# A change to a kernel

A Trainium2 kernel in raw Bass. Each change is traced through the code before it is run; then its result is given, and at the end why.

## The inputs

The reference program's inputs, by name, type and shape:

~~~text
x: float32 [2, 1024, 256]
ctx_1024: float32 [2, 154, 256]
g_xattn: float32 [4]
g_ffn: float32 [4]
L0_xattn_Wq: float32 [256, 256]
L0_xattn_Wk: float32 [256, 256]
L0_xattn_Wv: float32 [256, 256]
L0_xattn_gru_wih: float32 [768, 256]
L0_xattn_gru_whh: float32 [768, 256]
L0_xattn_gru_bih: float32 [768]
L0_xattn_gru_bhh: float32 [768]
L0_xattn_slot_norm_w: float32 [256]
L0_xattn_input_norm_w: float32 [256]
L0_ffn_packed_weight: int32 [16384]
L0_ffn_weight_scale: float32 [1]
L0_ffn_bias: float32 [256]
L1_xattn_wq: float32 [256, 256]
L1_xattn_bq: float32 [256]
L1_xattn_wk: float32 [256, 256]
L1_xattn_bk: float32 [256]
L1_xattn_wv: float32 [256, 256]
L1_xattn_bv: float32 [256]
L1_xattn_wo: float32 [256, 256]
L1_xattn_bo: float32 [256]
L1_ffn_weight: float32 [256, 256]
L1_ffn_aux_weight1: float32 [256, 256]
L1_ffn_aux_weight2: float32 [256, 256]
L1_ffn_bias: float32 [256]
L2_xattn_Wq: float32 [256, 256]
L2_xattn_bq: float32 [256]
L2_xattn_Wk: float32 [256, 256]
L2_xattn_bk: float32 [256]
L2_xattn_Wv: float32 [256, 256]
L2_xattn_bv: float32 [256]
L2_xattn_Wo: float32 [256, 256]
L2_xattn_bo: float32 [256]
L2_ffn_Wr: float32 [8, 256]
L2_ffn_br: float32 [8]
L2_ffn_W1: float32 [8, 1024, 256]
L2_ffn_b1: float32 [8, 1024]
L2_ffn_W2: float32 [8, 256, 1024]
L2_ffn_b2: float32 [8, 256]
L3_xattn_Wq: float32 [256, 256]
L3_xattn_bq: float32 [256]
L3_xattn_Wk: float32 [256, 256]
L3_xattn_bk: float32 [256]
L3_xattn_Wv: float32 [256, 256]
L3_xattn_bv: float32 [256]
L3_ffn_router_w: float32 [32, 256]
L3_ffn_router_bias: float32 [32]
L3_ffn_gate_w: float32 [32, 128, 256]
L3_ffn_up_w: float32 [32, 128, 256]
L3_ffn_down_w: float32 [32, 256, 128]
L3_ffn_sgate_w: float32 [512, 256]
L3_ffn_sup_w: float32 [512, 256]
L3_ffn_sdown_w: float32 [256, 512]
~~~

## The kernel

This version passes the check below. Parts that the changes do not touch are left out, as marked.

~~~python
import itertools
from contextlib import ExitStack
import concourse.bass as bass
from concourse import mybir
F32 = mybir.dt.float32
BF16 = mybir.dt.bfloat16
I32 = mybir.dt.int32
U32 = mybir.dt.uint32
ALU = mybir.AluOpType
ACT = mybir.ActivationFunctionType
AX = mybir.AxisListType
P = 128
B, S, D, M = 2, 1024, 256, 154
C = D // P
T = B * S // P
GT = 4
GN = GT * P
G = T // GT
# ... lines 19 to 25 left out
E4, K4, F4 = 32, 4, 128
NT4 = K4 * T + E4
NQ = NT4 // 4
REGION = T
SPARE = E4 * REGION
EX = 12
DX = D + EX
D5 = D + 4
FS = K4 * F4
E2, F2 = 8, 1024
NT2 = T + E2 - 1
# ... lines 37 to 41 left out
    def __init__(self, eng, sem, per_turn=0, turn=0):
        self.eng, self.sem, self.n = eng, sem, 0
# ... lines 44 to 53 left out
        self.sem, self.base, n = sem, {}, 0
# ... lines 55 to 57 left out
    def at(self, stage, n):
        return self.sem, self.base[stage] + n
class Alternate:
    def __init__(self, even, odd):
        self.series = even, odd
    def of(self, stage):
        return self.series[stage % 2].sem
    def at(self, stage, n):
        return self.series[stage % 2].at(stage, n)
def weight(ap):
    return ap.rearrange("(c p) n -> p c n", p=P)
def build(nc, d, out, last_stage):
    ctx = ExitStack()
    with ctx:
        def sb(name, shape, dt=F32):
            return ctx.enter_context(nc.sbuf_tensor(name, shape, dt))
        def sem(name):
            return ctx.enter_context(nc.semaphore(name))
        def series(name, totals):
            return Series(sem(name), totals)
        psum = ctx.enter_context(nc.psum_tensor("psum", [P, 8, 512], F32))
        bank = [psum[:, i] for i in range(8)]
        x_tok = sb("x_tok", [P, T, D])
# ... lines 81 to 92 left out
        xn = sb("xn", [P, G, GT, DX])
# ... lines 94 to 104 left out
        nwt = sb("nwt", [P, 2, 3, T])
        hT = carve(C * T * P).rearrange("p (c n) -> p c n", c=C)
# ... lines 107 to 137 left out
        rms16 = small[:, 0:T]
# ... lines 139 to 205 left out
        hact = xn[:].rearrange("p g t d -> p (g t d)")[:, 2048:4096].rearrange("p (u n) -> p u n", u=2)
        gathered5 = side[:, 0:T * D].rearrange("p (k d) -> p k d", d=D)
# ... lines 208 to 222 left out
        GU = arena[:, GU0:GU0 + E4 * C * 2 * F4].rearrange("p (e c n) -> p e c n", e=E4, c=C)
        DW = arena[:, DOWN0:DOWN0 + E4 * D].rearrange("p (e n) -> p e n", e=E4)
# ... lines 225 to 234 left out
        xn_flat = xn[:].rearrange("p g t d -> p (g t d)")
# ... lines 236 to 241 left out
        gathered7 = arena[:, GU0:GU0 + T * K4 * D].rearrange("p (t k d) -> p t k d", t=T, k=K4)
        before = sb("before", [P, P], BF16)
# ... lines 244 to 249 left out
        for s_, E_, K_, NT_, region in ((5, E2, 1, NT2, xq[:].rearrange("p u n -> p (u n)").bitcast(F32)),
                                      (7, E4, K4, NT4, arena[:, TAIL:TAIL + 2172])):
# ... lines 252 to 256 left out
            TT = T if s_ == 5 else GT
            route[s_] = dict(
# ... lines 259 to 265 left out
                earlier=part((T + 1) * E_ // 2, BF16).rearrange("p (t e) -> p t e", t=T + 1),
                place=part(TT * E_).rearrange("p (t e) -> p t e", t=TT),
                picked=(part(T * E_).rearrange("p (t e) -> p t e", t=T) if s_ == 5 else
                        part(GT * 2 * E4).rearrange("p (t k e) -> p t k e", t=GT, k=2)),
                slot=part(T * K_).rearrange("p (t k) -> p t k", k=K_),
                slot_i=part(T * K_, I32).rearrange("p (t k) -> p t k", k=K_),
# ... lines 272 to 343 left out
            yield ("rests", n, 0)
            yield ("values", n, 0)
            yield from most()
            yield ("values", n, 1)
            yield from most()
            if n + 2 >= G:
                yield from ahead("normalise", 4, n + 2 - G)
            yield ("weigh", n, 2)
            yield from most()
            yield ("untangle", n, 0)
            yield from most()
            yield from ahead("turn", n + 2, 0)
            yield from most()
            yield ("untangle", n, 1)
            yield from ahead("turn", n + 2, 1)
            yield from most()
            yield from token("normalise", 3, tri)
            yield from itertools.islice(second, 1)
            yield ("weigh", n, 3)
            yield from most()
            yield from ahead("query", n + 2, 0)
            yield from most()
            yield from token("tri_turn", tri, 0)
            yield from token("tri_turn", tri, 1)
            yield from most()
            yield ("rests", n, 2)
            yield ("values", n, 2)
            yield from most()
            yield ("values", n, 3)
            yield from ahead("query", n + 2, 1)
            yield ("untangle", n, 2)
            yield from token("tri", tri, 0)
            yield from token("tri", tri, 1)
            if n + 1 < SLOTS:
                yield ("shift", n + 1)
            yield ("untangle", n, 3)
        ring, emptied_by = {}, []
        for op in flow():
            if op[0] in ("turn", "query", "values", "untangle", "back", "project", "shift", "tri_turn", "tri", "second"):
                ring[op] = len(emptied_by)
                emptied_by.append("vector" if op[0] in ("untangle", "project", "tri") else "scalar")
        weighed_at = {(n, r): 5 * n + k for n in range(SLOTS) for k, r in enumerate((4, 0, 1, 2, 3))}
        x_loaded = [sem(f"x_loaded{b}") for b in range(B)]
        ctx_loaded = sem("ctx_loaded")
        gains_loaded = sem("gains_loaded")
        w0_loaded = sem("w0_loaded")
        unpacked_ready = sem("unpacked_ready")
        out_stored = sem("out_stored")
        w1_loaded = sem("w1_loaded")
        rows_loaded = sem("rows_loaded")
        w3_loaded = sem("w3_loaded")
        wmha_loaded = [sem(f"wmha_loaded{l}") for l in range(2)]
        rows_ready = sem("rows_ready")
        row_added = series("row_added", {s: G for s in (1, 2, 4, 6)})
        tern_ready = sem("tern_ready")
        xq_ready = sem("xq_ready")
        masks_made = sem("masks_made")
        project_ready = series("project_ready", {1: G})
        tri_folded = sem("tri_folded")
        tri_copied = sem("tri_copied")
        tri_tanh = sem("tri_tanh")
        ctx_made = sem("ctx_made")
        ctx_evicted = sem("ctx_evicted")
        context_done = sem("context_done")
        cvec_ready = series("cvec_ready", {l: 1 for l in range(2)})
        ring_filled = sem("ring_filled")
        ring_emptied = {k: sem(f"ring_emptied_{k}") for k in ("scalar", "vector")}
        most_done, most_found = sem("most_done"), sem("most_found")
        weigh_done, weighed = sem("weigh_done"), sem("weighed")
        neg_split = sem("neg_split")
        rows_summed = sem("rows_summed")
        ln_ready = {s: sem(f"ln_ready{s}") for s in (1, 2, 3, 4, 6, 7)}
        route_consts = sem("route_consts")
        zeroed = sem("zeroed")
        w5_loaded = sem("w5_loaded")
        expert5_loaded = sem("expert5_loaded")
        w1_tile = [sem(f"w1_tile{u}") for u in range(2)]
        logits_done, logits_read, hot_ready = (series(k, {s: G for s in (5, 7)}) for k in ("logits_done", "logits_read", "hot_ready"))
        earlier_ready = series("earlier_ready", {5: T, 7: T + 1})
        ranks_done, slots_ready = (series(k, {5: 1, 7: G}) for k in ("ranks_done", "slots_ready"))
# ... lines 424 to 430 stand in the diff
        chosen = series("chosen_ready", {5: NT2, 7: 4 * NQ})
        chosen_ready = chosen.sem
        in_turned, inT_ready = (series(k, {5: NT2, 7: 2 * NQ}) for k in ("in_turned", "inT_ready"))
        hidden_done = series("hidden_done", {5: 2 * NT2, 7: NQ})
        out_done, out_ready = (series(k, {5: NT2, 7: NQ}) for k in ("out_done", "out_ready"))
        hidden_turned = series("hidden_turned", {7: NQ})
        h_act = sem("h_act")
        extras5_ready, rowid5_made = (sem(k) for k in ("extras5_ready", "rowid5_made"))
        gathered_in = [series(f"gathered_in{g}", {s: 16 for s in (5, 7)}) for g in range(G)]
        (shares_shifted, shares_exp, shared_hid, shared_done, shared_added, shared_down, shared_tanh, qtanh_ready,
         qgate_ready, qhid_ready, qhidT_ready, w7_loaded) = (
            sem(k) for k in ("shares_shifted", "shares_exp", "shared_hid", "shared_done", "shared_added", "shared_down",
                             "shared_tanh", "qtanh_ready", "qgate_ready", "qhid_ready", "qhidT_ready", "w7_loaded"))
        ws_loaded = sem("ws_loaded")
        wr7_loaded = sem("wr7_loaded")
        sent = [series(f"sent{u}", {5: 16 * ((NT2 + 1 - u) // 2), 7: 16 * 4 * NQ // 2}) for u in range(2)]
        w6_loaded, max_found, max_turned, max_diag, max_spread, w6_rounded, kp_done, kp_ready, ctx6_done, ctx6_ready = (
            sem(k) for k in ("w6_loaded", "max_found", "max_turned", "max_diag", "max_spread", "w6_rounded", "kp_done",
                             "kp_ready", "ctx6_done", "ctx6_ready"))
        scored6, scores_read6, max_ready6, exp_ready6, turned6, main_copied6, rest_copied6, pv_done6 = (
            sem(k) for k in ("scored6", "scores_read6", "max_ready6", "exp_ready6", "turned6", "main_copied6",
                             "rest_copied6", "pv_done6"))
        consts_made = sem("consts_made")
        gains_ready = sem("gains_ready")
        dve_step = sem("dve_step")
        xn_ready = Alternate(series("xn_ready_even", {s: G for s in (0, 2, 4, 6)}), series("xn_ready_odd", {s: G for s in (1, 3, 5, 7)}))
        turned = series("turned", {0: G * C, 1: G, 5: G * C, 6: 2 * G * C})
        xnT_ready = series("xnT_ready", {0: G * C, 1: G, 5: G * C, 6: 2 * G * C})
        late_turns = {turn: i for i, turn in enumerate(((6, 0), (6, 1), (6, 2), (7, 0), (6, 3), (7, 1), (7, 2), (7, 3)))}
        h_ready = sem("h_ready")
        c_sq = sem("c_sq")
        c_rms = sem("c_rms")
        c_kv_copied = sem("c_kv_copied")
        context_summed = series("context_summed", {"squares": 1, "kv": 4, "kq": C, "vw": 4})
        context_copied = series("context_copied", {"gained": C, "kq": C, "vw": 4})
        sq_ready = sem("sq_ready")
        ms_ready = sem("ms_ready")
        diag_ready = sem("diag_ready")
        spread_ready = sem("spread_ready")
        spread_copied = sem("spread_copied")
        scores_ready = sem("scores_ready")
        scores_scaled = sem("scores_scaled")
        max_ready = sem("max_ready")
        sinv_spread = sem("sinv_spread")
        exp_ready = sem("exp_ready")
        sinv_ready = sem("sinv_ready")
        vws_ready = sem("vws_ready")
        attn_ready = sem("attn_ready")
        gate_done = {k: sem(f"gate_{k}_done") for k in ("hn", "r", "z", "xn")}
        gate_read = {k: sem(f"gate_{k}_read") for k in ("hn", "r", "z", "xn")}
        cand_ready = sem("cand_ready")
        slotsT_ready = sem("slotsT_ready")
        x_done = Alternate(series("x_done_even", {s: G for s in (0, 2, 4, 6)}), series("x_done_odd", {s: G for s in (1, 3, 5, 7)}))
        xs5 = nc.dram_tensor("xs5", (NT2 * P, D5), F32, kind="Internal").ap()
        ys5 = nc.dram_tensor("ys5", (1 + T * P + NT2 * P, D), F32, kind="Internal").ap()
        xs7 = nc.dram_tensor("xs7", ((SPARE + 1) * P, DX), F32, kind="Internal").ap()
        ys7 = nc.dram_tensor("ys7", (1 + T * P * K4 + NT4 * P, D), F32, kind="Internal").ap()
        block = ctx.enter_context(nc.Block())
        def route_constants_gpsimd(pool):
            pool.memset(zeros[:], 0.0).then_inc(route_consts, 1)
            pool.memset(ones_bf[:], 1.0).then_inc(route_consts, 1)
            pool.iota(iota_e[:], [[1, 32]], base=0, channel_multiplier=0,
                      allow_small_or_imprecise_dtypes=True).then_inc(route_consts, 1)
            pool.iota(iota_n[:], [[1, 96]], base=0, channel_multiplier=0,
                      allow_small_or_imprecise_dtypes=True).then_inc(route_consts, 1)
            pool.wait_ge(route_consts, 2)
            pool.affine_select(before[:], ones_bf[:], [[1, P]], ALU.is_gt, 0.0, base=0,
                               channel_multiplier=-1).then_inc(route_consts, 1)
            pool.affine_select(upto[:, 0], ones_bf[:, 0:32], [[1, 32]], ALU.is_gt, 0.0, base=0,
                               channel_multiplier=-1).then_inc(route_consts, 1)
            pool.affine_select(upto[:, 1], ones_bf[:, 0:32], [[1, 32]], ALU.is_ge, 0.0, base=0,
                               channel_multiplier=-1).then_inc(route_consts, 1)
        def place(s, g):
            return xnT7[g] if s == 7 else xnT[:, g % 2]
        def late_bank(s, g):
            return 6 if (s, g) == (7, G - 1) else 0
        def turn_late(pe, s, g):
            i, b = late_turns[s, g], late_bank(s, g)
            pe.wait_ge(*xn_ready.at(s, g + 1))
            for c in range(C):
                if b == 0 and i:
                    pe.wait_ge(*xnT_ready.at(6, (i - 1) * C + c + 1))
                for t in range(GT):
                    ins = pe.transpose(bank[b + c][:, t * P:(t + 1) * P], xn[:, g, t, c * P:(c + 1) * P], ident[:])
# ... lines 515 to 529 left out
        def ranks_tensor(pe, g):
# ... lines 531 to 533 left out
            if g == G - 1:
                pe.matmul(bank[5][0:E4, 128:129], r["earlier"][:, T], ones_bf[:, 0:1], start=True, stop=True)
# ... lines 536 to 551 left out
        def hot_vector(dve, ch, g):
# ... lines 553 to 567 left out
            dve.tensor_tensor(r["share"], r["top"][:, :, 0:K4], r["top"][:, :, 0:1].broadcast_to([P, GT, K4]),
                              ALU.subtract).then_inc(shares_shifted, 1)
            ch.settle()
            ch.step(dve.tensor_copy(r["index_f"], r["index"][:, :, 0:K4]))
# ... lines 572 to 574 left out
            ch.step(dve.tensor_tensor(r["hot"].rearrange("p t k e -> p (t k) e"),
                                      iota_e[:].unsqueeze(1).broadcast_to([P, GT * K4, E4]),
                                      r["index_f"].rearrange("p t k -> p (t k)").unsqueeze(2).broadcast_to([P, GT * K4, E4]),
# ... lines 578 to 587 left out
        def slots_vector(dve, ch, g):
# ... lines 589 to 596 left out
            ch.step(dve.tensor_tensor(xn[:, g, :, D + K4:D + 2 * K4], r["share"],
                                      r["total"].unsqueeze(2).broadcast_to([P, GT, K4]), ALU.mult))
# ... lines 599 to 602 left out
            for k in range(0, K4, 2):
# ... lines 604 to 609 left out
            ch.step(dve.tensor_copy(xn[:, g, :, D:D + K4], slot))
# ... lines 611 to 646 left out
        def route_tensor(pe, s, wr, wr_loaded, free):
# ... lines 648 to 662 left out
            pe.wait_ge(*earlier_ready.at(s, T))
            pe.wait_ge(*hot_ready.at(s, G))
            for n in range(T):
# ... lines 666 to 670 left out
            pe.matmul(bank[5][0:E, 0:1], r["earlier"][:, T], ones_bf[:, 0:1], start=True, stop=True).then_inc(count_done.sem, 1)
# ... lines 672 to 679 left out
            for g in range(G):
                if g >= 2:
                    act.wait_ge(*logits_done.at(s, g - 1))
                copy_turned(act, s, g, place(s, g))
        def route_vector(dve, ch, s, br):
            r = route[s]
            E, K, NT = r["E"], r["K"], r["NT"]
            dve.wait_ge(route_consts, 7)
            for g in range(G):
                ts_ = slice(g * GT, (g + 1) * GT)
                dve.wait_ge(*logits_done.at(s, g + 1))
                dve.tensor_tensor(r["logits"][:, ts_], bank[2 + g % 2][:, 0:GT * E].rearrange("p (t e) -> p t e", t=GT),
                                  br.unsqueeze(1).broadcast_to([P, GT, E]), ALU.add).then_inc(logits_read.sem, 1)
                dve.wait_ge(*logits_read.at(s, g + 1))
                for n in range(g * GT, (g + 1) * GT):
                    ch.step(dve.max(r["top"][:, n], r["logits"][:, n]))
                ch.settle()
                for n in range(g * GT, (g + 1) * GT):
                    ch.step(dve.max_index(r["index"][:, n], r["top"][:, n], r["logits"][:, n]))
                ch.settle()
                ch.step(dve.tensor_copy(r["index_f"][:, ts_], r["index"][:, ts_, 0:K]))
                ch.settle()
                ins = dve.tensor_tensor(r["hot"][:, ts_].rearrange("p t k e -> p (t k) e"),
                                        iota_e[:, 0:E].unsqueeze(1).broadcast_to([P, GT * K, E]),
                                        r["index_f"][:, ts_].rearrange("p t k -> p (t k)").unsqueeze(2).broadcast_to([P, GT * K, E]),
                                        ALU.is_equal)
                ch.step(ins)
                ch.settle()
                with nc.allow_low_precision(reason="sums of zeros and ones"):
                    dve.tensor_reduce(r["any_hot"][:, ts_], r["hot"][:, ts_].rearrange("p t k e -> p t e k"), AX.X,
                                      ALU.add).then_inc(hot_ready.sem, 1)
                for n in range(g * GT, (g + 1) * GT):
                    dve.wait_ge(*hot_ready.at(s, g + 1))
                    if n:
                        dve.wait_ge(*earlier_ready.at(s, n))
                        ins = dve.tensor_tensor(r["earlier"][:, n + 1], r["earlier"][:, n], r["any_hot"][:, n], ALU.add)
                    else:
                        ins = dve.tensor_copy(r["earlier"][:, 1], r["any_hot"][:, 0])
                    ins.then_inc(earlier_ready.sem, 1)
            dve.wait_ge(*count_done.at(s, 1))
            ch.step(dve.tensor_scalar(r["count_i"][0:E, 0:1], bank[5][0:E, 0:1], P - 1.0, None, ALU.add))
            ch.settle()
            ch.step(dve.tensor_scalar(r["count_i"][0:E, 1:2], r["count_i"][0:E, 0:1], 7, None, ALU.arith_shift_right))
            ch.settle()
            ch.step(dve.tensor_copy(r["count"][0:E, 0:1], r["count_i"][0:E, 1:2]))
            ch.settle()
            dve.tensor_scalar(r["tiles_b"][0:E], ones[0:E], r["count"][0:E, 0:1], None, ALU.mult).then_inc(tiles_ready.sem, 1)
            dve.wait_ge(*start_done.at(s, 1))
            ch.step(dve.tensor_copy(r["start"][:, 0:E], bank[6][:, 0:E]))
            ch.step(dve.tensor_copy(r["count"][0:E, 1:2], bank[6][0:E, E:E + 1]))
            ch.settle()
            dve.tensor_scalar(r["passed"][0:E, 0:NT], iota_n[0:E, 0:NT], r["count"][0:E, 1:2], None,
                              ALU.is_ge).then_inc(passed_ready.sem, 1)
            dve.wait_ge(*ranks_done.at(s, 1))
            ch.step(dve.scalar_tensor_tensor(r["place"], r["start"][:, 0:E].unsqueeze(1).broadcast_to([P, T, E]), float(P),
                                             bank[4][:, 0:T * E].rearrange("p (t e) -> p t e", t=T), ALU.mult, ALU.add))
            ch.settle()
            for k in range(K):
                ch.step(dve.tensor_tensor(r["picked"], r["hot"][:, :, k], r["place"], ALU.mult))
                ch.settle()
                ch.step(dve.tensor_reduce(r["slot"][:, :, k], r["picked"], AX.X, ALU.add))
                ch.settle()
            if s == 5:
                extras = xn[:].rearrange("p g t d -> p (g t) d")[:, :, D:D + 1]
                dve.tensor_copy(extras, r["slot"]).then_inc(extras5_ready, 1)
            dve.tensor_copy(r["slot_i"], r["slot"]).then_inc(slots_ready.sem, 1)
            dve.wait_ge(*expert_done.at(s, 1))
            ch.step(dve.tensor_scalar(r["expert_f"][0:1], bank[7][0:1, 0:NT], float(E - 1), None, ALU.min))
            ch.settle()
            dve.tensor_copy(r["expert"][0:1], r["expert_f"][0:1]).then_inc(expert_ready.sem, 1)
        def scatter_gpsimd(pool):
            pool.wait_ge(*slots_ready.at(5, 1))
            pool.wait_ge(zeroed, ZEROINGS * 16)
            pool.wait_ge(extras5_ready, 2)
            for n in range(T):
                pool.indirect_dma_start(xs5, bass.IndirectOffsetOnAxis(route[5]["slot_i"][:, n, 0:1].bitcast(U32), 0),
                                        xn[:, n // GT, n % GT, 0:D5], None).then_inc(scattered.sem, 16)
        def scatter7_gpsimd(pool, g):
            pool.wait_ge(*slots_ready.at(7, g + 1))
            for t in range(GT):
# ... lines 760 to 768 stand in the diff
            g, h = k // 4, k % 4
            if k == 0:
                pe.wait_ge(ws_loaded, 3 * 16)
                pe.wait_ge(scores_read6, 2 * G)
            elif k == 1:
                pe.wait_ge(*xnT_ready.at(6, late_turns[7, G - 1] * C))
            else:
                pe.wait_ge(shared_hid, k - 1)
            for b, w in zip(shared_banks(k), (sgate, sup)):
                for c in range(C):
                    ins = pe.matmul(bank[b], w[:, c, h * P:(h + 1) * P], place(7, g)[:, c],
                                    start=(c == 0), stop=(c == C - 1))
            ins.then_inc(shared_done, 1)
        def shared_down_tensor(pe, g):
            pe.wait_ge(shared_hid, 4 * (g + 1))
            for t in range(GT):
                if g and t % 2 == 0:
                    pe.wait_ge(shared_added, 2 * (g - 1) + t // 2 + 1)
                for h in range(4):
                    ins = pe.matmul(bank[6 + t // 2][:, (t % 2) * D:(t % 2 + 1) * D], hshared[:, h, t * P:(t + 1) * P],
                                    sdown[:, h], start=(h == 0), stop=(h == 3))
                if t % 2:
                    ins.then_inc(shared_down, 1)
        def shared_tensor(pe, first, last):
            for k in range(first, last):
                shared_hidden(pe, k)
                if k % 4 == 0 and k // 4 and k > first:
                    shared_down_tensor(pe, k // 4 - 1)
            shared_down_tensor(pe, last // 4 - 1)
        def share_scalar(act, g):
            act.wait_ge(shares_shifted, g + 1)
            act.activation(route[7]["share"], route[7]["share"], ACT.Exp).then_inc(shares_exp, 1)
        def shared_tanh_scalar(act, k):
            act.wait_ge(shared_done, k + 1)
            act.activation(tanh_s[:, k % 2], bank[shared_banks(k)[0]], ACT.Tanh, scale=0.5).then_inc(shared_tanh, 1)
        def shared_gate_vector(dve, ch, k):
            g, h = k // 4, k % 4
            gate, up = (bank[b] for b in shared_banks(k))
            dve.wait_ge(shared_tanh, k + 1)
            ch.step(dve.scalar_tensor_tensor(tanh_s[:, k % 2], tanh_s[:, k % 2], 1.0, gate, ALU.add, ALU.mult))
            if h == 0 and g:
                dve.wait_ge(shared_down, 2 * g)
            ch.settle()
            dve.scalar_tensor_tensor(hshared[:, h], tanh_s[:, k % 2], 0.5, up, ALU.mult, ALU.mult).then_inc(shared_hid, 1)
        def shared_add_vector(dve, g):
            for half in range(2):
                dve.wait_ge(shared_down, 2 * g + half + 1)
                t0 = g * GT + 2 * half
                xs = x_tok[:, t0:t0 + 2].rearrange("p t d -> p (t d)")
                dve.scalar_tensor_tensor(xs, bank[6 + half], gain(7), xs, ALU.mult, ALU.add).then_inc(shared_added, 1)
        def shared_vector(dve, ch, first, last):
            for k in range(first, last):
                shared_gate_vector(dve, ch, k)
                if k % 4 == 0 and k // 4 and k > first:
                    shared_add_vector(dve, k // 4 - 1)
            shared_add_vector(dve, last // 4 - 1)
        def quads_sync(sp):
            def load(q, u):
                for t in range(4):
# ... lines 828 to 838 stand in the diff
                load(q + 2, u)
            with sp.Fori(0, NQ // 2 - 1) as j:
                step(2 * j, 0)
                step(2 * j + 1, 1)
            for u in range(2):
                sp.wait_ge(*sent[u].at(7, NQ // 2 * 64))
            for g in range(G):
                sp.dma_start(gathered7[:, g * GT:(g + 1) * GT],
                             ys7[1 + g * GN * K4:1 + (g + 1) * GN * K4].rearrange("(t p k) d -> p t k d", p=P, k=K4)
                             ).then_inc(gathered_in[g].sem, 16)
        def quads_tensor(pe):
            ex = route[7]["expert"]
            def experts_of(q):
                word = pe.value_load(ex[0:1, bass.ds(q, 1)], min_val=0, max_val=E4 ** 4 - 1)
                return [(word >> (5 * t)) & (E4 - 1) for t in range(4)]
            def turn_in(u, turn):
                pe.wait_ge(*in_loaded[u].at(7, 64 * turn + 64))
                for c in range(C):
                    for t in range(4):
                        ins = pe.transpose(bank[c][:, t * P:(t + 1) * P], qin[:, u, t, c * P:(c + 1) * P], ident[:])
                    ins.then_inc(in_turned.sem, 1)
            def hidden(q, u, experts):
                pe.wait_ge(*inT_ready.at(7, 2 * q + 2))
                for t, e in enumerate(experts):
                    for c in range(C):
                        ins = pe.matmul(bank[2 + t // 2][:, (t % 2) * 2 * F4:(t % 2 + 1) * 2 * F4],
                                        qinT[:, u, c, t * P:(t + 1) * P],
                                        arena[:, bass.ds(e * (C * 2 * F4) + (GU0 + c * 2 * F4), 2 * F4)],
                                        start=(c == 0), stop=(c == C - 1))
                ins.then_inc(hidden_done.sem, 1)
            def turn_hidden(q, u):
                pe.wait_ge(qhid_ready, q + 1)
                for t in range(4):
                    ins = pe.transpose(bank[4][:, t * P:(t + 1) * P], qhid[:, u, t], ident[:])
                ins.then_inc(hidden_turned.sem, 1)
            def output(q, u, experts, first=False):
                if not first:
                    pe.wait_ge(*out_ready.at(7, q))
                pe.wait_ge(qhidT_ready, q + 1)
                for t, e in enumerate(experts):
                    ins = pe.matmul(bank[6 + t // 2][:, (t % 2) * D:(t % 2 + 1) * D], qhidT[:, u, t * P:(t + 1) * P],
                                    arena[:, bass.ds(e * D + DOWN0, D)], start=True, stop=True)
                ins.then_inc(out_done.sem, 1)
            def step(q, now):
                u = q % 2
                ahead = experts_of(q + 1)
                hidden(q + 1, 1 - u, ahead)
                turn_in(u, q // 2 + 1)
# ... lines 887 to 899 stand in the diff
            ahead = experts_of(NQ - 1)
            hidden(NQ - 1, 1, ahead)
            output(NQ - 2, 0, now)
            turn_hidden(NQ - 1, 1)
            output(NQ - 1, 1, ahead)
        def quads_scalar(act):
            def copy_in(q, u):
                for c in range(C):
                    act.wait_ge(*in_turned.at(7, 2 * q + c + 1))
                    act.activation(qinT[:, u, c], bank[c], ACT.Copy).then_inc(inT_ready.sem, 1)
            def tanh_gate(q, u):
                act.wait_ge(*hidden_done.at(7, q + 1))
                gate = psum[:, 2:4].rearrange("p b (t w n) -> p (b t) w n", t=2, w=2)[:, :, 0]
                act.activation(qtanh[:, u], gate, ACT.Tanh, scale=0.5).then_inc(qtanh_ready, 1)
            def copy_hidden(q, u):
                act.wait_ge(*hidden_turned.at(7, q + 1))
                act.activation(qhidT[:, u], bank[4], ACT.Copy).then_inc(qhidT_ready, 1)
            copy_in(0, 0)
            tanh_gate(0, 0)
            copy_in(1, 1)
            copy_hidden(0, 0)
            for q in range(NQ - 2):
                u = q % 2
                tanh_gate(q + 1, 1 - u)
                copy_in(q + 2, u)
                copy_hidden(q + 1, 1 - u)
            tanh_gate(NQ - 1, 1)
            copy_hidden(NQ - 1, 1)
        def quads_vector(dve):
            up = psum[:, 2:4].rearrange("p b (t w n) -> p (b t) w n", t=2, w=2)[:, :, 1]
            gate = psum[:, 2:4].rearrange("p b (t w n) -> p (b t) w n", t=2, w=2)[:, :, 0]
            def hidden(q, u):
                dve.wait_ge(qtanh_ready, q + 1)
                dve.scalar_tensor_tensor(qtanh[:, u], qtanh[:, u], 1.0, gate, ALU.add, ALU.mult).then_inc(qgate_ready, 1)
                dve.wait_ge(qgate_ready, q + 1)
                dve.scalar_tensor_tensor(qhid[:, u], qtanh[:, u], 0.5, up, ALU.mult, ALU.mult).then_inc(qhid_ready, 1)
            def select(q, u, turn):
                dve.wait_ge(*in_loaded[u].at(7, 64 * turn + 64))
                extras = qin[:, u, :, D:]
                four = slice(4 * q, 4 * q + 4) if isinstance(q, int) else bass.ds(q * 4, 4)
                dve.tensor_tensor(mine[:, u], extras[:, :, 0:K4], rowid[:, four].unsqueeze(2).broadcast_to([P, 4, K4]), ALU.is_equal).then_inc(chosen_ready, 1)
                dve.wait_ge(*chosen.at(7, 4 * q + 1))
                dve.tensor_tensor(picked7[:, u], extras[:, :, K4:].rearrange("p t (w k) -> p t w k", w=2),
                                  mine[:, u].unsqueeze(2).broadcast_to([P, 4, 2, K4]), ALU.mult).then_inc(chosen_ready, 1)
                dve.wait_ge(*chosen.at(7, 4 * q + 2))
                dve.tensor_reduce(weight_row[:, u], picked7[:, u], AX.X, ALU.add).then_inc(chosen_ready, 1)
                dve.wait_ge(*chosen.at(7, 4 * q + 3))
                dve.scalar_tensor_tensor(no_token[:, u], weight_row[:, u, :, 1], 0.0, unused_row[:, four], ALU.is_equal,
                                         ALU.mult).then_inc(chosen_ready, 1)
                dve.wait_ge(*chosen.at(7, 4 * q + 4))
                dve.sem_inc(selected7, 1)
            def copy_out(q, u):
                dve.wait_ge(selected7, q + 1)
                dve.tensor_tensor(row_i[:, u], no_token[:, u], weight_row[:, u, :, 1], ALU.add)
                dve.wait_ge(*out_done.at(7, q + 1))
                for t in range(4):
                    ins = dve.tensor_scalar(qout[:, u, t * D:(t + 1) * D], bank[6 + t // 2][:, (t % 2) * D:(t % 2 + 1) * D],
                                            weight_row[:, u, t, 0:1], None, ALU.mult)
                ins.then_inc(out_ready.sem, 1)
            dve.wait_ge(rowid_made, 2)
            hidden(0, 0)
            select(0, 0, 0)
            hidden(1, 1)
            select(1, 1, 0)
            copy_out(0, 0)
            select(2, 0, 1)
            hidden(2, 0)
            copy_out(1, 1)
            select(3, 1, 1)
            for j in range(1, NQ // 2 - 1):
                hidden(2 * j + 1, 1)
                dve.wait_ge(*sent[0].at(7, 64 * j))
                copy_out(2 * j, 0)
                select(2 * j + 2, 0, j + 1)
                hidden(2 * j + 2, 0)
                dve.wait_ge(*sent[1].at(7, 64 * j))
                copy_out(2 * j + 1, 1)
                select(2 * j + 3, 1, j + 1)
            hidden(NQ - 1, 1)
            for u in range(2):
# ... lines 980 to 988 left out
        def combine7_vector(dve, ch):
            dve.wait_ge(shared_added, 2 * G)
            ch.settle()
            for g in range(G):
                dve.wait_ge(*gathered_in[g].at(7, 16))
                xs = x_tok[:, g * GT:(g + 1) * GT]
                for k in range(K4):
                    ins = dve.tensor_tensor(xs, xs, gathered7[:, g * GT:(g + 1) * GT, k], ALU.add)
                    if k < K4 - 1:
# ... lines 998 to 1002 left out
        def expert_tiles_sync(sp):
# ... lines 1004 to 1011 left out
            sp.wait_ge(*scattered.at(5, T * 16))
# ... lines 1013 to 1100 left out
        def expert_tiles_vector(dve):
# ... lines 1102 to 1120 left out
            dve.wait_ge(*scattered.at(5, T * 16))
# ... lines 1122 to 1418 left out
        def layer_norm_parts(dve, ch, s, g):
# ... lines 1420 to 1441 left out
            for t in range(GT):
                ins = dve.tensor_scalar(xn[:, g, t, 0:D], x_tok[:, g * GT + t], meanvar[:, u, t, 0:1],
# ... lines 1444 to 1457 left out
        def turn_group(pe, s, g):
            pe.wait_ge(*xn_ready.at(s, g + 1))
            for c in range(C):
                if g >= 1:
                    pe.wait_ge(*xnT_ready.at(s, (g - 1) * C + c + 1))
                for t in range(GT):
                    ins = pe.transpose(bank[c][:, t * P:(t + 1) * P], xn[:, g, t, c * P:(c + 1) * P], ident[:])
# ... lines 1465 to 1469 left out
        def normalise_scalar(act, s, g):
            act.wait_ge(ln_ready[s], g + 1)
            for t in range(GT):
                ins = act.activation(xn[:, g, t, 0:D], x_tok[:, g * GT + t], ACT.Identity, bias=shift_ln[:, g, t:t + 1],
# ... lines 1474 to 1479 left out
        def slot_iterations_gpsimd(pool):
            for k in ("hn", "r", "z", "xn"):
# ... lines 1482 to 1629 left out
        def slot_iterations_tensor(pe):
# ... lines 1631 to 1645 left out
            def turn(it):
# ... lines 1647 to 1651 left out
                for q in range(G):
# ... lines 1653 to 1656 left out
                    elif q == 2:
# ... lines 1658 to 1660 left out
                        pe.wait_ge(gate_read["xn"], it * 8 + 8)
# ... lines 1662 to 1673 left out
                def gate_block(k, cols, w, rhs, start, stop):
                    for n, (lhs, r) in enumerate(zip(w, rhs)):
                        ins = pe.matmul(bank[dict(hn=4, r=5, z=6, xn=7)[k]][:], lhs[:, cols], r,
# ... lines 1677 to 1691 left out
                def input_part(q, o):
# ... lines 1693 to 1697 left out
                    if j >= 1:
                        pe.wait_ge(gate_read["xn"], it * 8 + 8 + j)
                    for gate, k in enumerate(("r", "z", "xn")):
                        rows = slice(32 * gate, 32 * gate + MR)
                        pe.matmul(bank[dict(r=5, z=6, xn=7)[k]][:], vWsr[rows, b, o * P:(o + 1) * P],
                                  e_rem[rows, b, n0:n0 + GN], start=(k == "xn"), stop=False,
                                  tile_position=(32 * gate, 0))
                    for gate, k in enumerate(("r", "z", "xn")):
# ... lines 1706 to 1817 left out
        def mha_tensor(pe):
# ... lines 1819 to 1828 left out
            def turn(n, c):
# ... lines 1830 to 1834 left out
                for t in range(GT):
                    ins = pe.transpose(dst[:, t * P:(t + 1) * P], xn[:, g, t, c * P:(c + 1) * P], ident[:])
# ... lines 1837 to 1935 left out
            def tri_turn(g, c):
                pe.wait_ge(*xn_ready.at(3, g + 1))
                dst = fill(("tri_turn", g, c))
                for t in range(GT):
                    ins = pe.transpose(dst[:, t * P:(t + 1) * P], xn[:, g, t, c * P:(c + 1) * P], ident[:])
# ... lines 1941 to 2002 left out
        def slot_iterations_scalar(act):
            act.wait_ge(c_rms, 4)
            def turn(it):
# ... lines 2006 to 2023 left out
                def candidate(q, o):
                    j = 2 * q + o
                    act.wait_ge(gate_read["xn"], it * 8 + 8 + j + 1)
# ... lines 2027 to 2141 left out
        def slot_iterations_vector(dve, main):
            steps = sem("slot_steps")
            def turn(it):
# ... lines 2145 to 2153 left out
                ch.step(dve.tensor_scalar(v, bank[0][:, 0:T], 1.0 / D, RMS_EPS, ALU.mult, ALU.add))
# ... lines 2155 to 2199 left out
                def argument(q, o):
# ... lines 2201 to 2204 left out
                    dve.wait_ge(gate_done["xn"], it * 8 + j + 1)
                    dve.tensor_tensor(cand[:, o], bank[7][:], gate_u[:, o], ALU.add).then_inc(gate_read["xn"], 1)
                def new_slots(q, o):
# ... lines 2208 to 2211 left out
                    dve.wait_ge(gate_done["xn"], it * 8 + 2 * q + 2)
# ... lines 2213 to 2263 left out
        def quantise(dve, ch, g):
            top, scale, back = (amax[:, g, k] for k in range(3))
            dve.wait_ge(*xn_ready.at(1, g + 1))
            ch.step(dve.tensor_reduce(top, xn[:, g, :, 0:D], AX.X, ALU.max, apply_absolute_value=True))
# ... lines 2268 to 2284 left out
            for t in range(GT):
                ch.step(dve.tensor_scalar(xn[:, g, t, 0:D], xn[:, g, t, 0:D], scale[:, t:t + 1], ROUND, ALU.mult, ALU.add))
# ... lines 2287 to 2289 left out
            flat = xn[:, g, :, 0:D]
# ... lines 2291 to 2442 left out
        def _(sp):
            for b in range(B):
                sp.dma_start(x_tok[:, b * T // B:(b + 1) * T // B],
# ... lines 2446 to 2494 left out
            if last_stage >= 7:
                sp.wait_ge(*x_done.at(5, G))
                sp.dma_start(sgate, weight(d["sgate"])).then_inc(ws_loaded, 16)
                sp.dma_start(sup, weight(d["sup"])).then_inc(ws_loaded, 16)
                sp.dma_start(sdown, weight(d["sdown"])).then_inc(ws_loaded, 16)
                for k in range(4):
                    sp.dma_start(GU[:, 8 * k:8 * k + 8].rearrange("p e c n -> p (e c) n"),
                                 d["gate_up"][8 * k * D:8 * (k + 1) * D].rearrange("(e p) n -> p e n", p=P)).then_inc(w7_loaded, 16)
                    if k < 3:
                        sp.dma_start(DW[:, 8 * k:8 * k + 8],
                                     d["down"][8 * k * F4:8 * (k + 1) * F4].rearrange("(e p) n -> p e n", p=P)).then_inc(w7_loaded, 16)
# ... lines 2506 to 2512 left out
        def _(pool):
# ... lines 2514 to 2537 left out
            if last_stage >= 5:
                tokens = xn[:].rearrange("p g t d -> p (g t) d")[:, :, D + 1:D + 4]
                pool.iota(tokens, [[P, T], [0, 3]], base=1, channel_multiplier=1,
# ... lines 2541 to 2544 left out
                pool.iota(unused_row5, [[P, NT2]], base=1 + T * P, channel_multiplier=1,
# ... lines 2546 to 2549 left out
            if last_stage >= 7:
                pool.iota(xn[:].rearrange("p g t d -> p (g t) d")[:, :, D + 2 * K4:], [[K4 * P, T], [1, K4]], base=1,
                          channel_multiplier=K4, allow_small_or_imprecise_dtypes=True).then_inc(rowid_made, 1)
# ... lines 2553 to 2555 left out
                pool.iota(unused_row, [[P, NT4]], base=1 + T * P * K4, channel_multiplier=1,
# ... lines 2557 to 2617 left out
def kernel(**inputs):
# ... lines 2619 to 2622 left out
    columns = lambda *v: np.ascontiguousarray(np.stack([w.reshape(-1, P).T for w in v], 1).reshape(P, -1))
    T_ = lambda w: np.ascontiguousarray(w.T)
# ... lines 2625 to 2653 left out
    lay |= {
        "gate_up": np.concatenate([a["L3_ffn_gate_w"].transpose(0, 2, 1), a["L3_ffn_up_w"].transpose(0, 2, 1)], 2).reshape(E4 * D, 2 * F4),
        "down": a["L3_ffn_down_w"].transpose(0, 2, 1).reshape(E4 * F4, D),
# ... lines 2657 to 2666 left out
~~~

## The check

Each version is built for the chip and then run in the instruction-level simulator with its race detector on. The run must end, and the outputs must be finite and agree with the reference within bounds. A version can fail by a data race, a semaphore race, a deadlock, NaN or inf, wrong values, a read of memory that it has not written, or a refusal by the build. The simulator fills memory that was never written with NaN and refuses most reads of bytes that still belong to an earlier tile.

## Change 1, to the kernel above

~~~diff
--- before.py
+++ after.py
@@ -424,7 +424,8 @@
         count_done, tiles_ready, start_done, passed_ready, expert_done, expert_ready = (
             series(k, {s: 1 for s in (5, 7)}) for k in (
                 "count_done", "tiles_ready", "start_done", "passed_ready", "expert_done", "expert_ready"))
-        scattered = series("scattered", {5: 16 * T, 7: 16 * T * 4})
+        scattered = series("scattered", {5: 16 * T})
+        rows_scattered = [sem(f"rows_scattered{u}") for u in range(2)]
         in_loaded = [series(f"in_loaded{u}", {5: 16 * ((NT2 + 1 - u) // 2), 7: 32 * NQ}) for u in range(2)]
         rowid_made = sem("rowid_made")
         selected5, selected7 = sem("selected5"), sem("selected7")
@@ -760,9 +761,9 @@
                 n = g * GT + t
                 for k in range(K4):
                     pool.indirect_dma_start(xs7, bass.IndirectOffsetOnAxis(r7["slot_i"][:, n, k:k + 1].bitcast(U32), 0),
-                                            xn[:, g, t], None).then_inc(scattered.sem, 16)
-                if t < GT - 1:
-                    pool.wait_ge(*scattered.at(7, 16 * K4 * (n + 1)))
+                                            xn[:, g, t], None).then_inc(rows_scattered[n % 2], 16)
+                if n:
+                    pool.wait_ge(rows_scattered[(n - 1) % 2], 16 * K4 * ((n - 1) // 2 + 1))
         def shared_banks(k):
             return (2, 3) if k % 2 == 0 else (0, 1)
         def shared_hidden(pe, k):
@@ -828,11 +829,12 @@
                     row = sp.value_load(first_row[0:1, bass.ds(4 * q + t, 1)], min_val=0, max_val=SPARE * P)
                     sp.dma_start(qin[:, u, t], xs7[bass.ds(row, P), :]).then_inc(in_loaded[u].sem, 16)
             sp.wait_ge(*expert_ready.at(7, 1))
-            sp.wait_ge(*scattered.at(7, T * K4 * 16))
+            for u in range(2):
+                sp.wait_ge(rows_scattered[u], T // 2 * K4 * 16)
             load(0, 0)
             load(1, 1)
             sp.wait_ge(shared_done, 4 * (G - 1))
-            sp.dma_start(DW[:, 24:32], d["down"][24 * F4:32 * F4].rearrange("(e p) n -> p e n", p=P)).then_inc(w7_loaded, 16)
+            sp.dma_start(DW[:, 24:32], d["down"][24 * F4:32 * F4].rearrange("(e p) n -> p e n", p=P)).then_inc(ws_loaded, 16)
             def step(q, u):
                 sp.wait_ge(*in_turned.at(7, 2 * (q + 1)))
                 sp.wait_ge(selected7, q + 1)
@@ -887,13 +889,14 @@
                 output(q, u, now, q == 0)
                 turn_hidden(q + 1, 1 - u)
                 return ahead
-            pe.wait_ge(w7_loaded, 8 * 16)
+            pe.wait_ge(w7_loaded, 7 * 16)
             turn_in(0, 0)
             pe.wait_ge(shared_hid, 4 * (G - 1))
             now = experts_of(0)
             hidden(0, 0, now)
             turn_in(1, 0)
             turn_hidden(0, 0)
+            pe.wait_ge(ws_loaded, 4 * 16)
             pe.wait_ge(shared_added, 2 * (G - 1))
             for q in range(NQ - 2):
                 now = step(q, now)
~~~

### Trace

1. The diff in order.
 - `scattered` keeps only stage 5. A new pair `rows_scattered[0..1]` takes the stage-7 scatters.
 - `scatter7_gpsimd`: increments go to `rows_scattered[n % 2]`. The wait trails by one token and no longer skips the last token of a group.
 - `quads_sync`: the single wait becomes two, each of `T // 2 * K4 * 16`.
 - `quads_sync`: the load of `DW[:, 24:32]` now increments `ws_loaded`, not `w7_loaded`.
 - `quads_tensor`: the `w7_loaded` wait drops from 128 to 112. A wait for `ws_loaded` at 64 is added after `turn_hidden(0, 0)`.

2. Constants. T = 2*1024/128 = 16, GT = 4, G = 4, K4 = 4, E4 = 32, NT4 = 96, NQ = 24. One token n issues four scatters of 16, so 64 per token. Each parity has 8 tokens, 512 in total. The SP wait is 16//2*4*16 = 512, which agrees with both semaphores.

3. Scatter waits by hand.
 - n=0: four scatters on semaphore 0, no wait.
 - n=1: four on semaphore 1, then wait for semaphore 0 at 16*4*(0//2+1) = 64.
 - n=2: four on semaphore 0 (goal 128), then wait for semaphore 1 at 64*(1//2+1) = 64.
 - n=7: (n-1) = 6, semaphore 0 at 64*4 = 256, tokens 0, 2, 4, 6.
 - n=15: semaphore 0 at 64*8 = 512.
 All are reachable from increments already issued.

4. Can another increment meet one of these waits early? The Trainium skill's page "DMA: Bandwidth & Descriptors" warns that two DMAs in flight on one semaphore can fill each other's count. At the n=2 issue, semaphore 0 already reached 64 at the n=1 wait, so only token 2's four DMAs are outstanding on it. The next wait on it is for 128, the total of everything issued. Token 4 issues only after the n=3 wait for 128. No partial count of a mixed set is ever used. At a group boundary, n=4 follows the n=3 wait, so the parity chain is unbroken, since n is global. It closes.

5. Does overlap of adjacent tokens collide in memory? Up to eight indirect writes into `xs7` can be in flight, against four inside most of the old groups. The old code skipped the wait at `t = GT - 1`, so tokens 3 and 4 could already overlap, eight in flight as well. Their destinations are `slot_i` rows, built as a fixed start row per expert plus rank, one row per (token, choice). They are distinct, and the scatter is a plain copy. Sources are `xn[:, g, t]`, read only. The descriptor load at its peak is the same eight. It closes.

6. Who relied on the old stage-7 count? SP's `load(0, 0)` reads `xs7` at dynamic rows. Before it stand both 512 waits, covering all 64 scatters. Later readers of `qin` wait for `in_loaded`, whose DMAs follow those waits in SP's program. The other `scattered.at` calls printed name stage 5. `Series.at` would fail on key 7 if a left-out line still used it; no printed line does.

7. Does stage 5 change? `scattered` is incremented T times by 16 in `scatter_gpsimd`, total 256, and `at(5, T * 16)` has the same base as before, because 5 is the first key. It is unchanged. The two extra semaphores bring the visible list to around 150, while the Trainium skill's overview gives the 256 on the core, of which some are reserved, so the build likely has room.

8. `w7_loaded` count. The SP block issues four GU loads and three DW loads (k < 3): 7*16 = 112. The PE wait is `7 * 16`, the full total, so no partial count is used. The GU quarter for every expert and DW for experts 0 to 23 are then present.

9. `ws_loaded` count. `sgate`, `sup` and `sdown` give 48. The fourth load brings 64. Question: can the fourth load fill the count for `shared_hidden` at k=0, `pe.wait_ge(ws_loaded, 3 * 16)`, while `sdown` is missing? SP issues it only after `sp.wait_ge(shared_done, 4 * (G - 1))` = 12. `shared_done` rises from matmuls that PE issues after the k=0 wait. So the increment is ordered behind that wait, and at 64 it is again the sum of all. It closes.

10. First read of `DW[:, 24:32]`. `output` reads `arena[:, bass.ds(e * D + DOWN0, D)]` with e up to 31. The calls before the new wait are `turn_in`, `experts_of`, `hidden(0, 0, now)`, `turn_in` and `turn_hidden(0, 0)`. `hidden` reads from GU0 only, and `turn_hidden` reads `qhid`. The first `output` is inside `step(0, now)`, after `ws_loaded` 64. The write side keeps its old `shared_done` 12 guard.

11. What else did the 128 wait carry? It implied that SP had passed `expert_ready`, the scatters and `shared_done` 12.
 - `experts_of(0)` reads `ex` after `turn_in(0, 0)`, whose `in_loaded[0]` wait at 64 is fed by loads issued after SP's `expert_ready` wait.
 - `shared_done` 12 comes from PE itself.
 - Banks 0 and 1, written by `turn_in(0, 0)`, were last used by shared block k=11. The old wait proved only that its matmuls were done, not DVE's reads. That protection comes from `shared_down_tensor(pe, 2)`, which waits for `shared_hid` 12 when `shared_tensor` ends at 12. The call site is left out, but the old wait did not supply this order, so nothing is lost.

12. Is there a cycle through the new PE wait? SP needs `shared_done` 12 before the DW load. The `shared_hid` wait at 12, earlier in `quads_tensor`, already requires those blocks done. SP's two `load` calls before it wait for nothing further from PE. `turn_hidden(0, 0)` needs `qhid_ready` 1, which comes from `hidden(0, 0)` through ScalarE and VectorE without DW. The added wait can be met.

13. Weighing. No fault follows from the printed lines. The riskiest new access is the read of DW experts 24 to 31 in the first `output`, closed by `pe.wait_ge(ws_loaded, 4 * 16)`. The second riskiest is the reuse of `ws_loaded`, closed by SP's `shared_done` wait. The remaining doubt is a left-out waiter on the old totals. The forecast is a pass.

Verdict before the run: it passes the check (chance of passing: 88 in 100).

### Result

The version passed the check. It also gave the right result on a Trainium2 chip.

## Why change 1 passed

A near version failed with a semaphore race:

~~~text
SemaphoreRace: Pool (I-1051) waits for semaphore $158 scattered >= 320, which can be met by Pool (I-1027) (incremented it to 272), Pool (I-1030) (incremented it to 288), Pool (I-1033) (incremented it to 304), Pool (I-1036) (incremented it to 320) and also by Pool (I-1039) (incremented it to 336), Pool (I-1042) (incremented it to 352), Pool (I-1045) (incremented it to 368), Pool (I-1048) (incremented it to 384): on hardware the wait may pass after either.
~~~

From that version to this one:

~~~diff
--- before.py
+++ after.py
@@ -425,5 +425,6 @@
             series(k, {s: 1 for s in (5, 7)}) for k in (
                 "count_done", "tiles_ready", "start_done", "passed_ready", "expert_done", "expert_ready"))
-        scattered = series("scattered", {5: 16 * T, 7: 16 * T * 4})
+        scattered = series("scattered", {5: 16 * T})
+        rows_scattered = [sem(f"rows_scattered{u}") for u in range(2)]
         in_loaded = [series(f"in_loaded{u}", {5: 16 * ((NT2 + 1 - u) // 2), 7: 32 * NQ}) for u in range(2)]
         rowid_made = sem("rowid_made")
@@ -761,7 +762,7 @@
                 for k in range(K4):
                     pool.indirect_dma_start(xs7, bass.IndirectOffsetOnAxis(r7["slot_i"][:, n, k:k + 1].bitcast(U32), 0),
-                                            xn[:, g, t], None).then_inc(scattered.sem, 16)
+                                            xn[:, g, t], None).then_inc(rows_scattered[n % 2], 16)
                 if n:
-                    pool.wait_ge(*scattered.at(7, 16 * K4 * n))
+                    pool.wait_ge(rows_scattered[(n - 1) % 2], 16 * K4 * ((n - 1) // 2 + 1))
         def shared_banks(k):
             return (2, 3) if k % 2 == 0 else (0, 1)
@@ -829,5 +830,6 @@
                     sp.dma_start(qin[:, u, t], xs7[bass.ds(row, P), :]).then_inc(in_loaded[u].sem, 16)
             sp.wait_ge(*expert_ready.at(7, 1))
-            sp.wait_ge(*scattered.at(7, T * K4 * 16))
+            for u in range(2):
+                sp.wait_ge(rows_scattered[u], T // 2 * K4 * 16)
             load(0, 0)
             load(1, 1)
~~~

The place most likely to break was the trailing wait in `scatter7_gpsimd`: after issuing token n's four scatters, Pool waits for token n-1's. The near version did this on one semaphore with `pool.wait_ge(*scattered.at(7, 16 * K4 * n))`. For n=1, with the stage-5 total of 256 as base, that is >= 320. Token 0's scatters raise it to 272, 288, 304 and 320. Token 1's, already issued, raise it to 336 through 384, which are the increments the message lists. The DMA page of the Trainium skill states the same rule: with two DMAs in flight on one semaphore, the later one's early engine completions can fill the earlier one's count.

`rows_scattered[n % 2]` removes this. Token n increments one semaphore, and the wait reads `rows_scattered[(n - 1) % 2]` for `16 * K4 * ((n - 1) // 2 + 1)`. That is everything issued so far on that semaphore: 64 at n=1, 128 at n=3, 512 at n=15. Token n+1 reuses the semaphore only after that wait. SP waits for 512 on both, all 16 tokens.

The other edit in the change also uses full totals: `w7_loaded` 7*16 = 112, `ws_loaded` 4*16 = 64. The wait for 64 precedes the first `output`, and the fourth `ws_loaded` increment is issued only after `shared_done` 12.

The trace in hindsight. Step 4 decided it: it named the hazard of two DMAs filling one count and closed it with the parity waits, which the near version's message confirms. Steps 2, 3, 8 and 9 recount correctly. Steps 6 and 7 lean on the `Series` constructor and step 11 on the call site of `shared_tensor`, all left out. The pass settles for the simulator, and the right result on one chip agrees, that no unseen waiter on the old totals breaks this version.

To carry over. When a DMA completion wait is moved to trail the next issue, check that each wait value equals everything issued so far on that semaphore, or that every increment it does not count is ordered after the wait or after the increments it counts; if a later batch that is ordered after neither is already in flight on it, the wait can be met by either batch.
